# A change to a kernel

A Trainium2 kernel in raw Bass. Each change is traced through the code before it is run; then its result is given, and at the end why.

## The inputs

The reference program's inputs, by name, type and shape:

~~~text
x: float32 [8, 112, 512]
ctx_512: float32 [8, 375, 128]
g_xattn: float32 [1]
g_ffn: float32 [1]
L0_xattn_Wq: float32 [2048, 512]
L0_xattn_w_kc_q: float32 [16, 128, 384]
L0_xattn_w_kc_kv: float32 [16, 128, 128]
L0_xattn_W_qr: float32 [16, 384, 64]
L0_xattn_W_kr: float32 [16, 128, 64]
L0_xattn_Wo: float32 [512, 2048]
L0_ffn_router_w: float32 [512, 8]
L0_ffn_w1: float32 [8, 512, 1024]
L0_ffn_w2: float32 [8, 1024, 1024]
L0_ffn_w3: float32 [8, 1024, 512]
~~~

## The kernel

This version passes the check below. Parts that the changes do not touch are left out, as marked.

~~~python
from contextlib import ExitStack
import numpy as np
import concourse.bass as bass
from concourse import mybir
ALU = mybir.AluOpType
ACT = mybir.ActivationFunctionType
AX_X = mybir.AxisListType.X
F32 = mybir.dt.float32
F32R = mybir.dt.float32r
U32 = mybir.dt.uint32
P = 128
B, S, D = 8, 112, 512
L, DC = 375, 128
LC, LP = 3, 125
LE = 376
H, KH, DQ, R = 16, 128, 384, 64
HQ = 4
NQ = H // HQ
DK = D // P
QC = DQ // P
NC2 = 2
TC = B * S // NC2
EPS = 1e-5
def three_pass(mm, out, lhs_hi, lhs_lo, rhs_hi, rhs_lo, first, last):
    mm(out, lhs_hi, rhs_hi, start=first, stop=False)
    mm(out, lhs_hi, rhs_lo, start=False, stop=False)
    return mm(out, lhs_lo, rhs_hi, start=False, stop=last)
def build_attention(nc, io, keep):
    acc, ident, ffn_gate = keep["acc"], keep["ident"], keep["ffn_gate"]
    with ExitStack() as ctx:
        def sb(name, shape, dt=F32):
            return ctx.enter_context(nc.sbuf_tensor(name, shape, dt))
        def sem(name):
            return ctx.enter_context(nc.semaphore(name))
        def psum(name, shape):
            return ctx.enter_context(nc.psum_tensor(name, shape, F32))
# ... lines 37 to 65 left out
        xn = setup.enter_context(nc.sbuf_tensor("xn", [S, B, D], F32))
        kvr = setup.enter_context(nc.sbuf_tensor("kvr", [LP, B * LC, DC], F32))
        kv_raw = setup.enter_context(nc.sbuf_tensor("kv_raw", [LP, B * LC, DC], F32))
        kv_rot = setup.enter_context(nc.sbuf_tensor("kv_rot", [LP, B * LC, DC], F32))
        cos_k = setup.enter_context(nc.sbuf_tensor("cos_k", [LP, LC, DC], F32))
        sin_k = setup.enter_context(nc.sbuf_tensor("sin_k", [LP, LC, DC], F32))
# ... lines 72 to 81 left out
        qhk_hi = queries.enter_context(nc.sbuf_tensor("qhk_hi", [P, 2, TC], F32R))
        qhk_lo = queries.enter_context(nc.sbuf_tensor("qhk_lo", [P, 2, TC], F32R))
        roped = queries.enter_context(nc.sbuf_tensor("roped", [P, 2, QC, TC], F32))
        turned = queries.enter_context(nc.sbuf_tensor("turned", [P, 2, QC, TC], F32))
        g_mat = queries.enter_context(nc.sbuf_tensor("g_mat", [P, 2, QC, DC], F32))
# ... lines 87 to 144 left out
        def latent_bank(c, i):
            return (bank_b + bank_q + bank_b[0:1])[QC * c + i]
        def score_bank(b, hh):
            return bank_b[(HQ * b + hh + 1) % 3]
        ROPE = [(0, 1, 2), (3, 4, 5, 6, 7)]
        KV_ORDER = (3, 4, 5, 6, 0, 1, 2, 7)
        def rope_context(engine, kind):
            half = DC // 2
            for n, b in enumerate(ROPE[kind]):
                at = slice(LC * b, LC * (b + 1))
                engine.tensor_tensor(kv_rot[:, at, 0:half], kv_raw[:, at, half:DC], sin_k[:, :, 0:half], ALU.mult).then_inc(rope_step[kind], 1)
                engine.tensor_tensor(kv_rot[:, at, half:DC], kv_raw[:, at, 0:half], sin_k[:, :, half:DC], ALU.mult).then_inc(rope_step[kind], 1)
                engine.tensor_tensor(kvr[:, at, :], kv_raw[:, at, :], cos_k[:], ALU.mult).then_inc(rope_step[kind], 1)
                engine.wait_ge(rope_step[kind], 3 * n + 3)
                engine.tensor_tensor(kvr[:, at, :], kvr[:, at, :], kv_rot[:, at, :], ALU.add).then_inc(kvr_ready[kind], 1)
        def wait_roped(engine, b):
            kind = 0 if b in ROPE[0] else 1
            engine.wait_ge(kvr_ready[kind], ROPE[kind].index(b) + 1)
        block = ctx.enter_context(nc.Block())
        HEAD_DMAS = 6 * 16
        @block.sync
        def _(sp):
            def load_head(h, s):
                for dst, name in ((wq_raw, "wq"), (wc_raw, "wc"), (wqr, "wqr"), (wkr, "wkr"), (wkv, "wkv"), (wo, "wo")):
                    sp.dma_start(dst[:, s], io[name][h]).then_inc(head_loaded[s], 16)
            for c in range(4):
                sp.dma_start(acc[:, 2 * c:2 * c + 2, :], io["x"].rearrange("(b s) d -> s b d", s=S)[:, 2 * c:2 * c + 2, :]).then_inc(x_loaded[c], 16)
            sp.dma_start(gate_col[:], io["g_xattn"].partition_broadcast(P)).then_inc(gate_loaded, 16)
            sp.dma_start(ffn_gate[:], io["g_ffn"].partition_broadcast(P)).then_inc(gate_loaded, 16)
            sp.dma_start(cos_k[:], io["cos_k"]).then_inc(kv_loaded, 16)
            sp.dma_start(sin_k[:], io["sin_k"]).then_inc(kv_loaded, 16)
            sp.dma_start(kv_raw[:].rearrange("p (b c) d -> p b c d", c=LC),
                         io["ctx"].rearrange("b (c p) d -> p b c d", p=LP)).then_inc(kv_loaded, 16)
            sp.dma_start(ident[:], io["ident"]).then_inc(ident_loaded, 16)
            load_head(0, 0)
            sp.dma_start(cos_q[:], io["cos_q"]).then_inc(const_loaded, 16)
            sp.dma_start(sin_q[:], io["sin_q"]).then_inc(const_loaded, 16)
            load_head(1, 1)
            with sp.Fori(0, H // 2 - 1) as i:
                for s in range(2):
                    sp.wait_ge(w_ready, 2 * (2 * i + s) + 2)
                    sp.sem_inc(w_slot_free, 1)
                    sp.wait_ge(gm_done, 2 * i + s + 1)
                    load_head(2 * i + s + 2, s)
        @block.gpsimd
        def _(pool):
            pool.memset(kvT_hi[:, :, L:LE].bitcast(F32), 0.0).then_inc(pad_ready, 1)
            pool.memset(kvT_lo[:, :, L:LE].bitcast(F32), 0.0).then_inc(pad_ready, 1)
            def low_part(h, s):
                pool.wait_ge(w_hi_ready, 2 * h + 1)
                pool.tensor_tensor(wq_lo[:, s], wq_raw[:, s], wq_hi[:, s].bitcast(F32), ALU.subtract).then_inc(w_ready, 1)
                pool.wait_ge(w_hi_ready, 2 * h + 2)
                pool.tensor_tensor(wc_lo[:, s], wc_raw[:, s], wc_hi[:, s].bitcast(F32), ALU.subtract).then_inc(w_ready, 1)
            pool.wait_ge(kv_loaded, 48)
            rope_context(nc.gpsimd, 1)
            pool.wait_ge(const_loaded, 32)
            with pool.Fori(0, NQ) as j:
                low_part(HQ * j, 0)
                low_part(HQ * j + 1, 1)
                for k in range(HQ):
                    for c in range(2):
                        for i in range(QC):
                            pool.wait_ge(swap_ready, QC * (2 * (HQ * j + k) + c) + i + 1)
                            v = turned[:, c, i, :].rearrange("p (b s) -> p b s", s=S)
                            pool.tensor_tensor(v, v, sin_q[:, i:i + 1, :].to_broadcast([P, B // 2, S]), ALU.mult).then_inc(sine_ready, 1)
                    if k + 2 < HQ:
                        low_part(HQ * j + k + 2, k % 2)
                for b in range(B):
                    for hh in range(HQ):
                        pool.wait_ge(inv_ready, HQ * (B * j + b) + hh + 1)
                        pool.tensor_tensor(probs[:, hh, :], probs[:, hh, :], rinv[:, hh:hh + 1].to_broadcast([S, L]), ALU.mult).then_inc(prob_ready, 1)
# ... lines 216 to 234 left out
                def g_and_m(k):
                    h = HQ * j + k
                    act.wait_ge(gm_done, h + 1)
                    if k >= 2:
                        act.wait_ge(u_done, 2 * (h - 2) + 2)
                    nc.scalar.activation(g_mat[:, k % 2, :, :], bank_g[0][:, 0:QC * DC].rearrange("p (c d) -> p c d", c=QC),
                                         ACT.Copy).then_inc(g_ready, 1)
                    nc.scalar.activation(m_hi[:, k, :], bank_m[:, :], ACT.Copy, scale=tanh_gate[:]).then_inc(m_hi_ready, 1)
                def q_high(k):
                    for c in range(2):
                        act.wait_ge(q_done, 2 * (HQ * j + k) + c + 1)
                        nc.scalar.activation(qhk_hi[:, c, :], bank_q[c][:, 0:TC], ACT.Copy).then_inc(q_hi_ready, 1)
                def u_high(k, c):
                    act.wait_ge(u_done, 2 * (HQ * j + k) + c + 1)
                    nc.scalar.activation(u_hi[:, k, c * TC:(c + 1) * TC], bank_g[1 - c][:, 0:TC], ACT.Copy).then_inc(u_hi_ready, 1)
                def exp(b, hh):
                    n = HQ * (B * j + b) + hh
                    act.wait_ge(max_ready, n + 1)
                    if b:
                        act.wait_ge(pT_done, n - HQ + 1)
                    nc.scalar.activation(probs[:, hh, :], score_bank(b, hh)[0:S, 0:L], ACT.Exp, bias=nmax[:, hh:hh + 1],
                                         accum_out=rowsum[:, hh:hh + 1]).then_inc(exp_ready, 1)
                def w_high(k):
                    t = k % 2
                    act.wait_ge(head_loaded[t], HEAD_DMAS * (2 * j + k // 2 + 1))
                    if k >= 2:
                        act.wait_ge(lat_done, 2 * QC * (HQ * j + k - 1))
                    nc.scalar.activation(wq_hi[:, t], wq_raw[:, t], ACT.Copy).then_inc(w_hi_ready, 1)
                    nc.scalar.activation(wc_hi[:, t], wc_raw[:, t], ACT.Copy).then_inc(w_hi_ready, 1)
# ... lines 264 to 293 left out
                def context_hi(b):
                    g = B * j + b
                    act.wait_ge(cx_done, g + 1)
                    if b >= 2:
                        act.wait_ge(o_done, g - 1)
                    nc.scalar.activation(cx_hi[:, b % 2, :], bank_m[:, 0:HQ * S], ACT.Copy).then_inc(cx_hi_ready, 1)
# ... lines 300 to 314 left out
        def _(dve):
# ... lines 316 to 345 left out
            with dve.Fori(0, NQ) as j:
                def m_low(k):
                    dve.wait_ge(m_hi_ready, HQ * j + k + 1)
                    nc.vector.scalar_tensor_tensor(out=m_lo[:, k, :], in0=bank_m[:, :], scalar=tanh_gate[:], in1=m_hi[:, k, :].bitcast(F32),
                                                   op0=ALU.mult, op1=ALU.subtract).then_inc(m_ready, 1)
                def q_low(k):
                    for c in range(2):
                        dve.wait_ge(q_hi_ready, 2 * (HQ * j + k) + c + 1)
                        nc.vector.tensor_tensor(qhk_lo[:, c, :], bank_q[c][:, 0:TC], qhk_hi[:, c, :].bitcast(F32), ALU.subtract).then_inc(q_ready, 1)
                def cosine_part(k, c, i):
                    n = QC * (2 * (HQ * j + k) + c) + i
                    dve.wait_ge(swap_ready, n + 1)
                    nc.vector.tensor_tensor(roped[:, c, i, :].rearrange("p (b s) -> p b s", s=S),
                                            latent_bank(c, i)[:, 0:TC].rearrange("p (b s) -> p b s", s=S),
                                            cos_q[:, i:i + 1, :].to_broadcast([P, B // 2, S]), ALU.mult).then_inc(cosine_ready, 1)
                def add_sine(k, c, i):
                    n = QC * (2 * (HQ * j + k) + c) + i
                    dve.wait_ge(cosine_ready, n + 1)
                    dve.wait_ge(sine_ready, n + 1)
                    nc.vector.tensor_tensor(roped[:, c, i, :], roped[:, c, i, :], turned[:, c, i, :], ALU.add).then_inc(rope_ready, 1)
                def u_low(k, c):
                    dve.wait_ge(u_hi_ready, 2 * (HQ * j + k) + c + 1)
                    nc.vector.tensor_tensor(u_lo[:, k, c * TC:(c + 1) * TC], bank_g[1 - c][:, 0:TC], u_hi[:, k, c * TC:(c + 1) * TC].bitcast(F32),
                                            ALU.subtract).then_inc(u_ready, 1)
                def row_max(b, hh):
                    n = HQ * (B * j + b) + hh
                    dve.wait_ge(sc_done, n + 1)
                    nc.vector.tensor_reduce(nmax[:, hh:hh + 1], score_bank(b, hh)[0:S, 0:L], AX_X, ALU.max,
                                            negate=True).then_inc(max_ready, 1)
                def invert_sum(b, hh):
                    n = HQ * (B * j + b) + hh
                    dve.wait_ge(exp_ready, n + 1)
                    nc.vector.reciprocal(rinv[:, hh:hh + 1], rowsum[:, hh:hh + 1]).then_inc(inv_ready, 1)
                def accumulate(b):
                    g = B * j + b
                    dve.wait_ge(o_done, g + 1)
                    nc.vector.tensor_tensor(acc[:, b, :], bank_q[b % 2][0:S, :], acc[:, b, :], ALU.add).then_inc(acc_ready, 1)
                def context_lo(b):
                    dve.wait_ge(cx_hi_ready, B * j + b + 1)
                    nc.vector.tensor_tensor(cx_lo[:, b % 2, :], bank_m[:, 0:HQ * S], cx_hi[:, b % 2, :].bitcast(F32),
                                            ALU.subtract).then_inc(cx_ready, 1)
                m_low(0)
                q_low(0)
# ... lines 389 to 412 left out
                for b in range(B):
                    g = B * j + b
                    for hh in range(HQ):
# ... lines 416 to 419 left out
                        nc.vector.tensor_tensor(pT_lo[:, b % 2, :, hh * S:(hh + 1) * S],
                                                bank_g[hh % 2][0:LP, 0:LC * S].rearrange("p (c s) -> p c s", c=LC),
                                                pT_hi[:, b % 2, :, hh * S:(hh + 1) * S].bitcast(F32), ALU.subtract).then_inc(pT_ready, 1)
                        if b + 1 < B:
                            invert_sum(b + 1, hh)
# ... lines 425 to 433 left out
        def _(pe):
# ... lines 435 to 451 left out
            with pe.Fori(0, NQ) as j:
                def g_and_m(k):
# ... lines 454 to 462 left out
                    if k:
                        pe.wait_ge(m_ready, h)
                    mm(bank_m[:, :], wkv[:, s, :], wo[:, s, :], start=True, stop=True).then_inc(gm_done, 1)
                def q_head(k):
                    s = k % 2
# ... lines 468 to 478 left out
                def latents(k, c):
                    m = 2 * (HQ * j + k) + c
                    pe.wait_ge(q_ready, m + 1)
                    pe.wait_ge(w_ready, 2 * (HQ * j + k) + 2)
                    for i in range(QC):
                        if c and i == QC - 1:
                            pe.wait_ge(cosine_ready, QC * (m - 1) + 1)
                        at = slice(i * P, (i + 1) * P)
                        three_pass(mm, latent_bank(c, i)[:, 0:TC], wc_hi[:, k % 2, at], wc_lo[:, k % 2, at],
                                   qhk_hi[:, c, :], qhk_lo[:, c, :], True, True).then_inc(lat_done, 1)
# ... lines 489 to 503 left out
                def scores(b, hh):
                    n = HQ * (B * j + b) + hh
                    if HQ * b + hh >= 3:
                        pe.wait_ge(exp_ready, n - 2)
                    at = slice(b * S, (b + 1) * S)
                    three_pass(mm, score_bank(b, hh)[0:S, 0:LE], u_hi[:, hh, at], u_lo[:, hh, at], kvT_hi[:, b, :], kvT_lo[:, b, :],
                               True, True).then_inc(sc_done, 1)
# ... lines 511 to 529 left out
                scores(0, 3)
                def turn(b, hh):
                    n = HQ * (B * j + b) + hh
                    pe.wait_ge(prob_ready, n + 1)
                    if HQ * b + hh >= 2:
                        pe.wait_ge(pT_ready, n - 1)
                    for c in range(LC):
                        last = nc.tensor.transpose(bank_g[hh % 2][0:LP, c * S:(c + 1) * S], probs[:, hh, c * LP:(c + 1) * LP], ident[0:S, 0:S])
                    last.then_inc(pT_done, 1)
                def attend(b, c):
                    g = B * j + b
                    if c == 0:
                        pe.wait_ge(pT_ready, HQ * g + HQ)
                        if b:
                            pe.wait_ge(cx_ready, g)
                    last = three_pass(mm, bank_m[:, 0:HQ * S], kvr_hi[:, LC * b + c, :], kvr_lo[:, LC * b + c, :],
                                      pT_hi[:, b % 2, c, :], pT_lo[:, b % 2, c, :], c == 0, c == LC - 1)
                    if c == LC - 1:
                        last.then_inc(cx_done, 1)
                def project(b, hh):
                    g = B * j + b
                    if hh == 0:
                        pe.wait_ge(cx_ready, g + 1)
                        if b >= 2:
                            pe.wait_ge(acc_ready, g)
                    at = slice(hh * S, (hh + 1) * S)
                    last = three_pass(mm, bank_q[b % 2][0:S, :], cx_hi[:, b % 2, at], cx_lo[:, b % 2, at], m_hi[:, hh, :], m_lo[:, hh, :],
                                      hh == 0, hh == HQ - 1)
                    if hh == HQ - 1:
                        last.then_inc(o_done, 1)
# ... lines 560 to 579 left out
E = 8
TOPK = 4
FI = 1024
FK = FI // P
CAP = 512
BLK = CAP // P
MAXOVF = TOPK * B * S // (CAP + 1)
NI = E + MAXOVF
NIT = 16
UNIT = 1024
NU = 16
RAW = 4
HOT = 3
AHEAD = 4
RING = 8
ROWS = B * S + CAP
def build_experts(nc, io, out, keep):
    acc, ident, ffn_gate = keep["acc"], keep["ident"], keep["ffn_gate"]
    assert B * S <= 2 * CAP
    with ExitStack() as ctx:
        def sb(name, shape, dt=F32):
            return ctx.enter_context(nc.sbuf_tensor(name, shape, dt))
        def sem(name):
            return ctx.enter_context(nc.semaphore(name))
        def psum(name, shape):
            return ctx.enter_context(nc.psum_tensor(name, shape, F32))
        xn_rows = nc.dram_tensor("xn_rows", [ROWS, D], F32, kind="Internal").ap()
        sum_rows = out
        bank_h = [psum(f"bank_h{i}", [P, 512]) for i in range(3)]
        bank_y = [psum(f"bank_y{i}", [P, 512]) for i in range(BLK)]
        bank_t = psum("bank_t", [P, 512])
        raw = sb("raw", [P, RAW, UNIT])
        w_hi = sb("w_hi", [P, RING, UNIT], F32R)
        w_lo = sb("w_lo", [P, RING, UNIT], F32R)
        iota = sb("iota", [S, CAP])
        pad_row = sb("pad_row", [P, BLK])
        pos_tab = sb("pos_tab", [S, NIT, B])
        row_tab = sb("row_tab", [S, NIT, B, 4], F32R)
        experts = sb("experts", [1, NIT], mybir.dt.int32)
        n_items = sb("n_items", [1, 1], mybir.dt.int32)
        idx_next = sb("idx_next", [P, BLK], U32)
        idx = sb("idx", [P, BLK], U32)
        gate_next = sb("gate_next", [P, BLK])
        gate = sb("gate", [P, BLK])
        lists = sb("lists", [P, BLK, 4])
        row_f = sb("row_f", [P, BLK])
        routing = ExitStack()
        def rb(name, shape, dt=F32):
            return routing.enter_context(nc.sbuf_tensor(name, shape, dt))
# ... lines 629 to 635 left out
        before = rb("before", [S, E, E])
# ... lines 637 to 654 left out
        count = rb("count", [P, E])
# ... lines 656 to 665 left out
        xT_hi = sb("xT_hi", [P, DK, CAP], F32R)
        xT_lo = sb("xT_lo", [P, DK, CAP], F32R)
        h_full = sb("h_full", [P, 2, CAP])
        h_hi = [sb(f"h{i}_hi", [P, FK, CAP], F32R) for i in (1, 2)]
        h_lo = [sb(f"h{i}_lo", [P, FK, CAP], F32R) for i in (1, 2)]
        y_sb = sb("y_sb", [P, BLK, D])
        route_loaded = sem("route_loaded")
        rows_stored = sem("rows_stored")
        zeros_ready = sem("zeros_ready")
# ... lines 675 to 689 left out
        unit_lo = sem("unit_lo")
        unit_used = sem("unit_used")
        hot_ready = sem("hot_ready")
        hot_used = sem("hot_used")
        list_step = sem("list_step")
# ... lines 695 to 702 left out
        h_done = sem("h_done")
        h_hi_ready = sem("h_hi_ready")
        h_ready = sem("h_ready")
        y_done = sem("y_done")
        cur_ready = sem("cur_ready")
        y_ready = sem("y_ready")
        scattered = sem("scattered")
        y_free = sem("y_free")
        def turn_bank(n, i):
            return bank_y[i] if isinstance(n, int) else bank_t
        block = ctx.enter_context(nc.Block())
        TURN_H = (14, 15)
        TURN_W = (12, 13)
        LAG = 2
        def unit_of(m):
            return m // 2 if m < FK else m - FK + 4
        def items_count(eng):
            eng.wait_ge(tables_ready, 2)
            return eng.value_load(n_items[0:1, 0:1], min_val=E, max_val=NI)
        @block.sync
        def _(sp):
            def load(e, u):
                sp.dma_start(raw[:, u % RAW, :], io["units"][bass.ds(e, 1), u].rearrange("e p n -> (e p) n")).then_inc(raw_loaded[u % RAW], 16)
            for dst, name in ((router, "router"), (before, "before"), (upper, "upper"), (ones, "ones"), (token_row, "token_row"),
                              (expert_id, "expert_id"), (pad_row, "pad_row")):
                sp.dma_start(dst[:], io[name]).then_inc(route_loaded, 16)
            sp.dma_start(iota[:], io["iota"].partition_broadcast(S)).then_inc(route_loaded, 16)
            for u in range(AHEAD):
                load(0, u)
            sp.dma_start(sum_rows[0:B * S, :].rearrange("(b s) d -> s b d", s=S), acc[:]).then_inc(rows_stored, 16)
            sp.wait_ge(zeros_ready, 1)
            for rows in (xn_rows, sum_rows):
                sp.dma_start(rows[B * S:ROWS, :].rearrange("(i p) d -> p i d", p=P), zeros[:].unsqueeze(1).to_broadcast([P, BLK, D])).then_inc(rows_stored, 16)
            sp.wait_ge(xn2_ready, B)
            sp.dma_start(xn_rows[0:B * S, :].rearrange("(b s) d -> s b d", s=S), xn2[:]).then_inc(rows_stored, 16)
            items = items_count(sp)
            with sp.Fori(0, items) as w:
                e = sp.value_load(experts[0:1, bass.ds(w, 1)], min_val=0, max_val=E - 1)
                for u in range(NU - AHEAD):
                    sp.wait_ge(unit_lo, NU * w + u + 1)
                    sp.sem_inc(load_begins, 1)
                    load(e, u + AHEAD)
                e = sp.value_load(experts[0:1, bass.ds(w + 1, 1)], min_val=0, max_val=E - 1)
                for u in range(NU - AHEAD, NU):
                    sp.wait_ge(unit_lo, NU * w + u + 1)
                    sp.sem_inc(load_begins, 1)
                    load(e, u + AHEAD - NU)
            sp.wait_ge(rows_stored, 64)
            sp.wait_ge(y_free, items + 1)
            sp.sem_inc(load_begins, 1)
        @block.gpsimd
        def _(pool):
            pool.memset(zeros[:], 0.0).then_inc(zeros_ready, 1)
            pool.sem_inc(y_free, 1)
            for u in range(AHEAD):
                pool.wait_ge(unit_hi, u + 1)
                pool.tensor_tensor(w_lo[:, u, :], raw[:, u, :], w_hi[:, u, :].bitcast(F32), ALU.subtract).then_inc(unit_lo, 1)
            pool.wait_ge(rows_stored, 64)
            def gather(n):
                pool.wait_ge(idx_ready, n + 1)
                pool.sem_inc(gather_begins, 1)
                for i in range(BLK):
                    pool.indirect_dma_start(xg[:, i, :], None, xn_rows, bass.IndirectOffsetOnAxis(ap=idx_next[:, i:i + 1], axis=0)).then_inc(gathered[i], 16)
            gather(0)
            items = items_count(pool)
            with pool.Fori(0, items) as w:
                gather(w + 1)
                pool.wait_ge(y_ready, BLK * w + BLK)
                pool.sem_inc(scatter_begins, 1)
                for i in range(BLK):
                    pool.indirect_dma_start(sum_rows, bass.IndirectOffsetOnAxis(ap=idx[:, i:i + 1], axis=0), y_sb[:, i, :], None,
                                            compute_op=ALU.add).then_inc(scattered, 16)
                pool.wait_ge(scattered, 16 * BLK * (w + 1))
                pool.sem_inc(y_free, 1)
        @block.scalar
        def _(act):
            act.wait_ge(eps2_ready, 1)
            for half in (slice(0, B // 2), slice(B // 2, B)):
                act.wait_ge(mv2_ready, half.stop)
                nc.scalar.activation(rstd[:, half], mean_var[:, half, 1], ACT.Sqrt, bias=eps_col[0:S]).then_inc(std2_ready, 1)
            def unit(w, u):
                act.wait_ge(raw_loaded[u % RAW], 16 * ((NU // RAW) * w + u // RAW + 1))
                if AHEAD <= u < RING - 1:
                    act.wait_ge(unit_used, (AHEAD - 1) * w + u - AHEAD + 1)
                elif u == RING - 1:
                    act.wait_ge(y_done, BLK * w + BLK)
                elif RING <= u < RING + 4:
                    act.wait_ge(h_done, 2 * FK * w + 2 * (u - RING) + 2)
                elif u >= RING + 4:
                    act.wait_ge(h_done, 2 * FK * w + FK + u - RING - 4 + 1)
                nc.scalar.activation(w_hi[:, u % RING, :], raw[:, u % RAW, :], ACT.Copy).then_inc(unit_hi, 1)
            def turned(n, i):
                act.wait_ge(xT_done, BLK * n + i + 1)
                nc.scalar.activation(xT_hi[:, :, i * P:(i + 1) * P], turn_bank(n, i)[:, :].rearrange("p (k s) -> p k s", k=DK), ACT.Copy).then_inc(xT_hi_ready, 1)
            for b in range(B):
                act.wait_ge(xn2T_done, b + 1)
                nc.scalar.activation(xn2T[:, :, b * S:(b + 1) * S], bank_h[b % 3][:, 0:DK * S].rearrange("p (k s) -> p k s", k=DK),
                                     ACT.Copy).then_inc(xn2T_ready, 1)
                if b % 2:
                    unit(0, b // 2)
            act.wait_ge(shifted_ready, 1)
            nc.scalar.activation(prob[:], prob[:], ACT.Exp).then_inc(exp2_ready, 1)
            for i in range(BLK):
                turned(0, i)
            items = items_count(act)
            with act.Fori(0, items) as w:
                for m in range(2 * FK):
                    n = 2 * FK * w + m
                    act.wait_ge(h_done, n + 1)
                    if m >= 2:
                        act.wait_ge(h_ready, n - 1)
                    nc.scalar.activation(h_full[:, m % 2, :], bank_h[m % 3][:, :], ACT.Silu)
                    nc.scalar.activation(h_hi[m // FK][:, m % FK, :], bank_h[m % 3][:, :], ACT.Silu).then_inc(h_hi_ready, 1)
                    if m >= FK or m % 2:
                        unit(w, AHEAD + unit_of(m))
                    if m in TURN_H:
                        turned(w + 1, TURN_H.index(m))
                for u in range(NU - 4, NU):
                    unit(w, AHEAD + u)
                    if u in TURN_W:
                        turned(w + 1, len(TURN_H) + TURN_W.index(u))
                act.wait_ge(cur_ready, w + 1)
                for i in range(BLK):
                    act.wait_ge(y_done, BLK * w + i + 1 + BLK)
                    if i == 0:
                        act.wait_ge(y_free, w + 1)
                    nc.scalar.activation(y_sb[:, i, :], bank_y[i][:, :], ACT.Copy, scale=gate[:, i:i + 1]).then_inc(y_ready, 1)
        @block.vector
        def _(dve):
            v = nc.vector
            steps = [0]
            def then(ins):
                steps[0] += 1
                ins.then_inc(route_step, 1)
                dve.wait_ge(route_step, steps[0])
            v.memset(eps_col[:], EPS).then_inc(eps2_ready, 1)
            for h, half in enumerate((range(0, B // 2), range(B // 2, B))):
# ... lines 840 to 847 left out
                for b in half:
                    v.tensor_scalar(xn2[:, b, :], acc[:, b, :], mean_var[:, b, 0:1], rstd[:, b:b + 1], ALU.subtract, ALU.mult).then_inc(xn2_ready, 1)
            dve.wait_ge(route_loaded, 16 * 8)
            v.tensor_copy(upper_r[:], upper[:])
# ... lines 852 to 864 left out
            then(v.tensor_reduce(rank[:], pair[:], AX_X, ALU.add))
            v.tensor_scalar(mask_r[:], rank[:], float(TOPK), None, ALU.is_lt).then_inc(mask_ready, 1)
            then(v.tensor_scalar(mask[:], rank[:], float(TOPK), None, ALU.is_lt))
            then(v.tensor_reduce(lmax[:], logits[:], AX_X, ALU.max))
            v.tensor_tensor(prob[:], logits[:], lmax[:].unsqueeze(2).to_broadcast([S, B, E]), ALU.subtract).then_inc(shifted_ready, 1)
            dve.wait_ge(exp2_ready, 1)
            then(v.tensor_tensor(prob[:], prob[:], mask[:], ALU.mult))
# ... lines 872 to 883 left out
            dve.sem_inc(tables_ready, 1)
            def unit(w, u):
                dve.wait_ge(unit_hi, NU * w + u + 1)
                v.tensor_tensor(w_lo[:, u % RING, :], raw[:, u % RAW, :], w_hi[:, u % RING, :].bitcast(F32), ALU.subtract).then_inc(unit_lo, 1)
            def hot(n, b):
                dve.wait_ge(hot_used, B * n + b + 1)
                v.tensor_scalar(onehot[:, b % HOT, :], iota[:], pos_tab[:, bass.ds(n, 1), b], None, ALU.is_equal).then_inc(hot_ready, 1)
            def make_list(n):
                dve.wait_ge(hot_used, B * n + B + HOT)
                v.tensor_copy(lists[:], bank_t[:, 0:BLK * 4].rearrange("p (i c) -> p i c", c=4)).then_inc(list_step, 1)
                dve.wait_ge(list_step, 4 * n + 1)
                v.tensor_scalar(row_f[:], lists[:, :, 1], -1.0, 1.0, ALU.mult, ALU.add).then_inc(list_step, 1)
                dve.wait_ge(list_step, 4 * n + 2)
                v.tensor_tensor(row_f[:], row_f[:], pad_row[:], ALU.mult).then_inc(list_step, 1)
                dve.wait_ge(list_step, 4 * n + 3)
                v.tensor_tensor(idx_next[:], row_f[:], lists[:, :, 0], ALU.add).then_inc(idx_ready, 1)
                v.tensor_tensor(gate_next[:], lists[:, :, 2], lists[:, :, 3], ALU.add).then_inc(list_step, 1)
            def turned(n, i):
                dve.wait_ge(xT_hi_ready, BLK * n + i + 1)
                at = slice(i * P, (i + 1) * P)
                v.tensor_tensor(xT_lo[:, :, at], turn_bank(n, i)[:, :].rearrange("p (k s) -> p k s", k=DK), xT_hi[:, :, at].bitcast(F32),
                                ALU.subtract).then_inc(xT_ready, 1)
            dve.wait_ge(rows_stored, 64)
            for b in range(B):
                hot(0, b)
            make_list(0)
            then(v.tensor_scalar(ovf[:], count[:], float(CAP), None, ALU.is_gt))
            then(v.tensor_tensor(ovf_pair[0:S], before[:], ovf[0:S].unsqueeze(1).to_broadcast([S, E, E]), ALU.mult))
            then(v.tensor_reduce(ovf_at[0:S], ovf_pair[0:S], AX_X, ALU.add))
            then(v.tensor_tensor(sel[0:S], ovf_at[0:S].unsqueeze(1).to_broadcast([S, E, E]),
                                 expert_id[0:S].unsqueeze(2).to_broadcast([S, E, E]), ALU.is_equal))
            v.tensor_copy(items_f[0:S, 0:E], expert_id[0:S])
            then(v.tensor_tensor(sel[0:S], sel[0:S], ovf[0:S].unsqueeze(1).to_broadcast([S, E, E]), ALU.mult))
# ... lines 917 to 927 left out
            then(v.tensor_copy(row_tab[:, E:2 * E, :, 2], gate_ovf[:]))
            v.tensor_tensor(row_tab[:, E:2 * E, :, 3], gate_ovf[:], row_tab[:, E:2 * E, :, 2].bitcast(F32), ALU.subtract).then_inc(tables_ready, 1)
            for i in range(BLK):
                turned(0, i)
            dve.wait_ge(unit_lo, AHEAD)
            items = items_count(dve)
            with dve.Fori(0, items) as w:
                for m in range(2 * FK):
                    dve.wait_ge(h_hi_ready, 2 * FK * w + m + 1)
                    v.tensor_tensor(h_lo[m // FK][:, m % FK, :], h_full[:, m % 2, :], h_hi[m // FK][:, m % FK, :].bitcast(F32),
                                    ALU.subtract).then_inc(h_ready, 1)
                    if m >= FK or m % 2:
                        unit(w, AHEAD + unit_of(m))
                    if m == FK // 2:
                        dve.wait_ge(y_free, w + 1)
                        dve.wait_ge(list_step, 4 * w + 4)
                        v.tensor_copy(idx[:], idx_next[:])
                        v.tensor_copy(gate[:], gate_next[:]).then_inc(cur_ready, 1)
                    if m < B:
                        hot(w + 1, m)
                    if m == B + LAG:
                        dve.wait_ge(cur_ready, w + 1)
                        make_list(w + 1)
                    if m in TURN_H:
                        turned(w + 1, TURN_H.index(m))
                for u in range(NU - 4, NU):
                    unit(w, AHEAD + u)
                    if u in TURN_W:
                        turned(w + 1, len(TURN_H) + TURN_W.index(u))
        @block.tensor
        def _(pe):
            mm = nc.tensor.matmul
            def logits_of(b):
                pe.wait_ge(xn2T_ready, b + 1)
                for k in range(DK):
                    last = mm(bank_t[0:S, b * E:(b + 1) * E], xn2T[:, k, b * S:(b + 1) * S], router[:, k, :], start=(k == 0), stop=(k == DK - 1))
                return last
# ... lines 965 to 984 left out
            pe.sem_inc(hot_used, HOT)
            def lists_of(n, b):
                pe.wait_ge(hot_ready, B * n + b + 1)
                for i in range(BLK):
                    last = mm(bank_t[:, 4 * i:4 * i + 4], onehot[:, b % HOT, i * P:(i + 1) * P],
                              row_tab[:, bass.ds(n, 1), b, :].rearrange("s o c -> s (o c)"),
                              start=(b == 0 and i == 0), stop=(b == B - 1), skip_group_check=True)
                last.then_inc(hot_used, 1)
            def turn(n, i):
                if i and turn_bank(n, i) is bank_t:
                    pe.wait_ge(xT_ready, BLK * n + i)
                pe.wait_ge(gathered[i], 16 * (n + 1))
                for k in range(DK):
                    last = nc.tensor.transpose(turn_bank(n, i)[:, k * P:(k + 1) * P], xg[:, i, k * P:(k + 1) * P], ident[:])
                last.then_inc(xT_done, 1)
            pe.wait_ge(tables_ready, 1)
            for b in range(B):
                lists_of(0, b)
            for i in range(BLK):
                turn(0, i)
            items = items_count(pe)
            with pe.Fori(0, items) as w:
                pe.wait_ge(xT_ready, BLK * w + BLK)
                for m in range(2 * FK):
                    layer2 = m >= FK
                    n = 2 * FK * w + m
                    u = unit_of(m)
                    pe.wait_ge(unit_lo, NU * w + u + 1)
                    if m >= 3:
                        pe.wait_ge(h_ready, n - 2)
                    kk = FK if layer2 else DK
                    for k in range(kk):
                        if m == FK:
                            pe.wait_ge(h_ready, 2 * FK * w + k + 1)
                        at = slice(k * P, k * P + P) if layer2 else slice(k * 2 * P + (m % 2) * P, k * 2 * P + (m % 2) * P + P)
                        src_hi = h_hi[0][:, k, :] if layer2 else xT_hi[:, k, :]
                        src_lo = h_lo[0][:, k, :] if layer2 else xT_lo[:, k, :]
                        last = three_pass(mm, bank_h[m % 3][:, :], w_hi[:, u % RING, at], w_lo[:, u % RING, at], src_hi, src_lo,
                                          k == 0, k == kk - 1)
                    last.then_inc(h_done, 1)
                    if LAG <= m < B + LAG:
                        lists_of(w + 1, m - LAG)
                    if m in TURN_H:
                        turn(w + 1, TURN_H.index(m))
                for u in range(12, NU):
                    pe.wait_ge(unit_lo, NU * w + u + 1)
                    for i in range(BLK):
                        for c in range(2):
                            k = 2 * (u - 12) + c
                            if i == 0:
                                pe.wait_ge(h_ready, 2 * FK * w + FK + k + 1)
                            at = slice(c * D, (c + 1) * D)
                            tok = slice(i * P, (i + 1) * P)
                            last = three_pass(mm, bank_y[i][:, :], h_hi[1][:, k, tok], h_lo[1][:, k, tok], w_hi[:, u % RING, at], w_lo[:, u % RING, at],
                                              k == 0, k == FK - 1)
                        if u == NU - 1:
                            last.then_inc(y_done, 1)
                    if u < NU - 1:
                        last.then_inc(unit_used, 1)
                    if u in TURN_W:
                        turn(w + 1, len(TURN_H) + TURN_W.index(u))
def rope_tables(length, dim):
    inv = (np.float32(1.0) / np.float32(10000.0) ** (np.arange(0, dim, 2, dtype=np.float32) / np.float32(dim))).astype(np.float32)
    f = np.arange(length, dtype=np.float32)[:, None] * inv[None, :]
    return np.repeat(np.cos(f), 2, axis=-1), np.repeat(np.sin(f), 2, axis=-1)
def latent_order():
    lower = np.arange(DQ // 2).reshape(QC, P // 2)
    return np.concatenate([lower, lower + DQ // 2], axis=1).reshape(-1)
# ... lines 1053 to 1086 left out
def program(nc, io, out):
    with nc.sbuf_tensor("acc", [S, B, D], F32) as acc, nc.sbuf_tensor("ident", [P, P], F32) as ident, \
            nc.sbuf_tensor("ffn_gate", [P, 1], F32) as ffn_gate:
        keep = {"acc": acc, "ident": ident, "ffn_gate": ffn_gate}
        build_attention(nc, io, keep)
        build_experts(nc, io, out, keep)
def kernel(**inputs):
# ... lines 1094 to 1098 left out
    for name, a in (layouts(x) | constants()).items():
        arrays["in_" + name] = np.ascontiguousarray(a)
        io[name] = nc.dram_tensor("in_" + name, a.shape, F32, kind="ExternalInput").ap()
    out = nc.dram_tensor("out_x", [ROWS, D], F32, kind="ExternalOutput").ap()
# ... lines 1103 to 1106 left out
~~~

## The check

Each version is built for the chip and then run in the instruction-level simulator with its race detector on. The run must end, and the outputs must be finite and agree with the reference within bounds. A version can fail by a data race, a semaphore race, a deadlock, NaN or inf, wrong values, a read of memory that it has not written, or a refusal by the build. The simulator fills memory that was never written with NaN and refuses most reads of bytes that still belong to an earlier tile.

## Change 1, to the kernel above

~~~diff
--- before.py
+++ after.py
@@ -583,6 +583,7 @@
 FK = FI // P
 CAP = 512
 BLK = CAP // P
+NARROW = CAP - P // 2
 MAXOVF = TOPK * B * S // (CAP + 1)
 NI = E + MAXOVF
 NIT = 16
@@ -595,7 +596,7 @@
 ROWS = B * S + CAP
 def build_experts(nc, io, out, keep):
     acc, ident, ffn_gate = keep["acc"], keep["ident"], keep["ffn_gate"]
-    assert B * S <= 2 * CAP
+    assert B * S <= CAP + NARROW
     with ExitStack() as ctx:
         def sb(name, shape, dt=F32):
             return ctx.enter_context(nc.sbuf_tensor(name, shape, dt))
@@ -616,6 +617,7 @@
         pos_tab = sb("pos_tab", [S, NIT, B])
         row_tab = sb("row_tab", [S, NIT, B, 4], F32R)
         experts = sb("experts", [1, NIT], mybir.dt.int32)
+        wide = sb("wide", [1, NIT], mybir.dt.int32)
         n_items = sb("n_items", [1, 1], mybir.dt.int32)
         idx_next = sb("idx_next", [P, BLK], U32)
         idx = sb("idx", [P, BLK], U32)
@@ -719,6 +721,12 @@
         def items_count(eng):
             eng.wait_ge(tables_ready, 2)
             return eng.value_load(n_items[0:1, 0:1], min_val=E, max_val=NI)
+        def by_width(eng, w, layers):
+            is_wide = eng.value_load(wide[0:1, bass.ds(w, 1)], min_val=0, max_val=1)
+            with eng.If(is_wide > 0):
+                layers(CAP)
+            with eng.Else():
+                layers(NARROW)
         @block.sync
         def _(sp):
             def load(e, u):
@@ -730,7 +738,7 @@
             for u in range(AHEAD):
                 load(0, u)
             sp.dma_start(sum_rows[0:B * S, :].rearrange("(b s) d -> s b d", s=S), acc[:]).then_inc(rows_stored, 16)
-            sp.wait_ge(zeros_ready, 1)
+            sp.wait_ge(zeros_ready, 2)
             for rows in (xn_rows, sum_rows):
                 sp.dma_start(rows[B * S:ROWS, :].rearrange("(i p) d -> p i d", p=P), zeros[:].unsqueeze(1).to_broadcast([P, BLK, D])).then_inc(rows_stored, 16)
             sp.wait_ge(xn2_ready, B)
@@ -753,6 +761,7 @@
         @block.gpsimd
         def _(pool):
             pool.memset(zeros[:], 0.0).then_inc(zeros_ready, 1)
+            pool.memset(y_sb[:, BLK - 1, :], 0.0).then_inc(zeros_ready, 1)
             pool.sem_inc(y_free, 1)
             for u in range(AHEAD):
                 pool.wait_ge(unit_hi, u + 1)
@@ -806,27 +815,30 @@
                 turned(0, i)
             items = items_count(act)
             with act.Fori(0, items) as w:
-                for m in range(2 * FK):
-                    n = 2 * FK * w + m
-                    act.wait_ge(h_done, n + 1)
-                    if m >= 2:
-                        act.wait_ge(h_ready, n - 1)
-                    nc.scalar.activation(h_full[:, m % 2, :], bank_h[m % 3][:, :], ACT.Silu)
-                    nc.scalar.activation(h_hi[m // FK][:, m % FK, :], bank_h[m % 3][:, :], ACT.Silu).then_inc(h_hi_ready, 1)
-                    if m >= FK or m % 2:
-                        unit(w, AHEAD + unit_of(m))
-                    if m in TURN_H:
-                        turned(w + 1, TURN_H.index(m))
-                for u in range(NU - 4, NU):
-                    unit(w, AHEAD + u)
-                    if u in TURN_W:
-                        turned(w + 1, len(TURN_H) + TURN_W.index(u))
-                act.wait_ge(cur_ready, w + 1)
-                for i in range(BLK):
-                    act.wait_ge(y_done, BLK * w + i + 1 + BLK)
-                    if i == 0:
-                        act.wait_ge(y_free, w + 1)
-                    nc.scalar.activation(y_sb[:, i, :], bank_y[i][:, :], ACT.Copy, scale=gate[:, i:i + 1]).then_inc(y_ready, 1)
+                def layers(width):
+                    for m in range(2 * FK):
+                        n = 2 * FK * w + m
+                        act.wait_ge(h_done, n + 1)
+                        if m >= 2:
+                            act.wait_ge(h_ready, n - 1)
+                        nc.scalar.activation(h_full[:, m % 2, 0:width], bank_h[m % 3][:, 0:width], ACT.Silu)
+                        nc.scalar.activation(h_hi[m // FK][:, m % FK, 0:width], bank_h[m % 3][:, 0:width], ACT.Silu).then_inc(h_hi_ready, 1)
+                        if m >= FK or m % 2:
+                            unit(w, AHEAD + unit_of(m))
+                        if m in TURN_H:
+                            turned(w + 1, TURN_H.index(m))
+                    for u in range(NU - 4, NU):
+                        unit(w, AHEAD + u)
+                        if u in TURN_W:
+                            turned(w + 1, len(TURN_H) + TURN_W.index(u))
+                    act.wait_ge(cur_ready, w + 1)
+                    for i in range(BLK):
+                        act.wait_ge(y_done, BLK * w + i + 1 + BLK)
+                        if i == 0:
+                            act.wait_ge(y_free, w + 1)
+                        rows = min(P, width - i * P)
+                        nc.scalar.activation(y_sb[0:rows, i, :], bank_y[i][0:rows, :], ACT.Copy, scale=gate[0:rows, i:i + 1]).then_inc(y_ready, 1)
+                by_width(act, w, layers)
         @block.vector
         def _(dve):
             v = nc.vector
@@ -907,6 +919,8 @@
             for b in range(B):
                 hot(0, b)
             make_list(0)
+            v.tensor_scalar(wide[:, 0:E], count[0:1, :], float(NARROW), None, ALU.is_gt)
+            v.tensor_scalar(wide[:, E:NIT], count[0:1, :], 0.0, None, ALU.mult)
             then(v.tensor_scalar(ovf[:], count[:], float(CAP), None, ALU.is_gt))
             then(v.tensor_tensor(ovf_pair[0:S], before[:], ovf[0:S].unsqueeze(1).to_broadcast([S, E, E]), ALU.mult))
             then(v.tensor_reduce(ovf_at[0:S], ovf_pair[0:S], AX_X, ALU.add))
@@ -932,28 +946,30 @@
             dve.wait_ge(unit_lo, AHEAD)
             items = items_count(dve)
             with dve.Fori(0, items) as w:
-                for m in range(2 * FK):
-                    dve.wait_ge(h_hi_ready, 2 * FK * w + m + 1)
-                    v.tensor_tensor(h_lo[m // FK][:, m % FK, :], h_full[:, m % 2, :], h_hi[m // FK][:, m % FK, :].bitcast(F32),
-                                    ALU.subtract).then_inc(h_ready, 1)
-                    if m >= FK or m % 2:
-                        unit(w, AHEAD + unit_of(m))
-                    if m == FK // 2:
-                        dve.wait_ge(y_free, w + 1)
-                        dve.wait_ge(list_step, 4 * w + 4)
-                        v.tensor_copy(idx[:], idx_next[:])
-                        v.tensor_copy(gate[:], gate_next[:]).then_inc(cur_ready, 1)
-                    if m < B:
-                        hot(w + 1, m)
-                    if m == B + LAG:
-                        dve.wait_ge(cur_ready, w + 1)
-                        make_list(w + 1)
-                    if m in TURN_H:
-                        turned(w + 1, TURN_H.index(m))
-                for u in range(NU - 4, NU):
-                    unit(w, AHEAD + u)
-                    if u in TURN_W:
-                        turned(w + 1, len(TURN_H) + TURN_W.index(u))
+                def layers(width):
+                    for m in range(2 * FK):
+                        dve.wait_ge(h_hi_ready, 2 * FK * w + m + 1)
+                        v.tensor_tensor(h_lo[m // FK][:, m % FK, 0:width], h_full[:, m % 2, 0:width], h_hi[m // FK][:, m % FK, 0:width].bitcast(F32),
+                                        ALU.subtract).then_inc(h_ready, 1)
+                        if m >= FK or m % 2:
+                            unit(w, AHEAD + unit_of(m))
+                        if m == FK // 2:
+                            dve.wait_ge(y_free, w + 1)
+                            dve.wait_ge(list_step, 4 * w + 4)
+                            v.tensor_copy(idx[:], idx_next[:])
+                            v.tensor_copy(gate[:], gate_next[:]).then_inc(cur_ready, 1)
+                        if m < B:
+                            hot(w + 1, m)
+                        if m == B + LAG:
+                            dve.wait_ge(cur_ready, w + 1)
+                            make_list(w + 1)
+                        if m in TURN_H:
+                            turned(w + 1, TURN_H.index(m))
+                    for u in range(NU - 4, NU):
+                        unit(w, AHEAD + u)
+                        if u in TURN_W:
+                            turned(w + 1, len(TURN_H) + TURN_W.index(u))
+                by_width(dve, w, layers)
         @block.tensor
         def _(pe):
             mm = nc.tensor.matmul
@@ -1005,44 +1021,46 @@
             items = items_count(pe)
             with pe.Fori(0, items) as w:
                 pe.wait_ge(xT_ready, BLK * w + BLK)
-                for m in range(2 * FK):
-                    layer2 = m >= FK
-                    n = 2 * FK * w + m
-                    u = unit_of(m)
-                    pe.wait_ge(unit_lo, NU * w + u + 1)
-                    if m >= 3:
-                        pe.wait_ge(h_ready, n - 2)
-                    kk = FK if layer2 else DK
-                    for k in range(kk):
-                        if m == FK:
-                            pe.wait_ge(h_ready, 2 * FK * w + k + 1)
-                        at = slice(k * P, k * P + P) if layer2 else slice(k * 2 * P + (m % 2) * P, k * 2 * P + (m % 2) * P + P)
-                        src_hi = h_hi[0][:, k, :] if layer2 else xT_hi[:, k, :]
-                        src_lo = h_lo[0][:, k, :] if layer2 else xT_lo[:, k, :]
-                        last = three_pass(mm, bank_h[m % 3][:, :], w_hi[:, u % RING, at], w_lo[:, u % RING, at], src_hi, src_lo,
-                                          k == 0, k == kk - 1)
-                    last.then_inc(h_done, 1)
-                    if LAG <= m < B + LAG:
-                        lists_of(w + 1, m - LAG)
-                    if m in TURN_H:
-                        turn(w + 1, TURN_H.index(m))
-                for u in range(12, NU):
-                    pe.wait_ge(unit_lo, NU * w + u + 1)
-                    for i in range(BLK):
-                        for c in range(2):
-                            k = 2 * (u - 12) + c
-                            if i == 0:
-                                pe.wait_ge(h_ready, 2 * FK * w + FK + k + 1)
-                            at = slice(c * D, (c + 1) * D)
-                            tok = slice(i * P, (i + 1) * P)
-                            last = three_pass(mm, bank_y[i][:, :], h_hi[1][:, k, tok], h_lo[1][:, k, tok], w_hi[:, u % RING, at], w_lo[:, u % RING, at],
-                                              k == 0, k == FK - 1)
-                        if u == NU - 1:
-                            last.then_inc(y_done, 1)
-                    if u < NU - 1:
-                        last.then_inc(unit_used, 1)
-                    if u in TURN_W:
-                        turn(w + 1, len(TURN_H) + TURN_W.index(u))
+                def layers(width):
+                    for m in range(2 * FK):
+                        layer2 = m >= FK
+                        n = 2 * FK * w + m
+                        u = unit_of(m)
+                        pe.wait_ge(unit_lo, NU * w + u + 1)
+                        if m >= 3:
+                            pe.wait_ge(h_ready, n - 2)
+                        kk = FK if layer2 else DK
+                        for k in range(kk):
+                            if m == FK:
+                                pe.wait_ge(h_ready, 2 * FK * w + k + 1)
+                            at = slice(k * P, k * P + P) if layer2 else slice(k * 2 * P + (m % 2) * P, k * 2 * P + (m % 2) * P + P)
+                            src_hi = h_hi[0][:, k, 0:width] if layer2 else xT_hi[:, k, 0:width]
+                            src_lo = h_lo[0][:, k, 0:width] if layer2 else xT_lo[:, k, 0:width]
+                            last = three_pass(mm, bank_h[m % 3][:, 0:width], w_hi[:, u % RING, at], w_lo[:, u % RING, at], src_hi, src_lo,
+                                              k == 0, k == kk - 1)
+                        last.then_inc(h_done, 1)
+                        if LAG <= m < B + LAG:
+                            lists_of(w + 1, m - LAG)
+                        if m in TURN_H:
+                            turn(w + 1, TURN_H.index(m))
+                    for u in range(12, NU):
+                        pe.wait_ge(unit_lo, NU * w + u + 1)
+                        for i in range(BLK):
+                            for c in range(2):
+                                k = 2 * (u - 12) + c
+                                if i == 0:
+                                    pe.wait_ge(h_ready, 2 * FK * w + FK + k + 1)
+                                at = slice(c * D, (c + 1) * D)
+                                tok = slice(i * P, min((i + 1) * P, width))
+                                last = three_pass(mm, bank_y[i][0:min(P, width - i * P), :], h_hi[1][:, k, tok], h_lo[1][:, k, tok], w_hi[:, u % RING, at], w_lo[:, u % RING, at],
+                                                  k == 0, k == FK - 1)
+                            if u == NU - 1:
+                                last.then_inc(y_done, 1)
+                        if u < NU - 1:
+                            last.then_inc(unit_used, 1)
+                        if u in TURN_W:
+                            turn(w + 1, len(TURN_H) + TURN_W.index(u))
+                by_width(pe, w, layers)
 def rope_tables(length, dim):
     inv = (np.float32(1.0) / np.float32(10000.0) ** (np.arange(0, dim, 2, dtype=np.float32) / np.float32(dim))).astype(np.float32)
     f = np.arange(length, dtype=np.float32)[:, None] * inv[None, :]
~~~

### Trace

1. Hunks, in order.
- `NARROW = CAP - P // 2` is 448. The assert becomes `B * S <= CAP + NARROW`, 896 <= 960.
- New SBUF buffer `wide` [1, 16] int32, 64 bytes.
- `by_width` loads `wide[0, w]` on one engine and emits `layers(512)` under If and `layers(448)` under Else.
- sp waits `zeros_ready` for 2 instead of 1.
- pool adds a memset of `y_sb[:, 3, :]` that increments `zeros_ready`.
- act: loop body wrapped. Silu reads `bank_h` and writes `h_full`, `h_hi` over `0:width`; the `y_sb` copies use `rows` partitions.
- dve: two `tensor_scalar` writes of `wide` from `count[0:1, :]`; `h_lo` over `0:width`; body wrapped.
- pe: moving operands and `bank_h` cut to `0:width`; `tok` and the `bank_y` partitions cut; body wrapped.

2. Space. `wide` adds 64 bytes, and the total must be looked at because it is close.
- `acc` 16384, `ident` 512, `ffn_gate` 4, `raw` 16384, `w_hi` and `w_lo` 65536, `iota` 2048.
- `pos_tab` 512, `row_tab` 2048, `experts` 64, and about 180 for the other small tables.
- `xT` pair 16384, `h_full` 4096, the four `h` buffers 65536, `y_sb` 8192. This comes to about 197,900.
- `xg` and `onehot` are declared in left-out lines. Their uses suggest 8192 and 6144, giving about 212,200 against about 208 KiB. A few hundred bytes would remain after `wide`.

The sum cannot be closed exactly, but it gives no overflow.

3. That sum shows that `routing` buffers (`xn2` alone is 16 KiB) cannot also coexist with the later ones, so they probably share memory with `xT_hi` onward. Does the early memset of `y_sb[:, 3, :]` then hit live routing data? Between the start of `xT_hi` and `y_sb` lie 16384 + 4096 + 65536 = 86016 bytes. The memset slice is the last 2 KiB of `y_sb`, 92160 bytes in less `P`-row padding effects, so it starts at 86016 + 6144 = 92160. The routing tensors whose shapes can be inferred are `xn2` at 16 KiB, `xn2T` at about 14 KiB, `zeros` at 2 KiB and small tables, far below 90 KiB. The closing line of `routing` is left out, but the sizes keep the slice clear.

4. Who writes `wide` before its first read? DVE writes columns 0:8 with `count > 448` and columns 8:16 with `count * 0.0`. Each source is [1, 8] and each destination [1, 8], in SBUF, fp32 to int32 giving 1 or 0. `count` is read by `ovf` two lines later, so it is ready there. Neither write has a semaphore. The later `row_tab[:, E:2 * E, :, 3]` subtraction carries `tables_ready`, behind several `then` waits. The Trainium skill's TensorE and PSUM pages call the VectorE queue strict FIFO, and its VectorE page says a next op does not start until the pipe empties but warns that this is no visibility fence for an immediate reader. Here the readers come after many intervening ops and a semaphore, and that page names one intervening op or a semaphore as sufficient. `items_count` on act, dve and pe waits for `tables_ready` 2 before the loop, hence before every load of `wide`. Nothing rewrites it. Closed.

5. Do the three engines agree on a branch? All read the same `wide[0, w]`, with w at most 13 of 16. Even a mixed choice would keep counts, since both branches have identical semaphore traffic. For w = 0: 16 `h_done`, 16 `h_hi_ready`, 16 `h_ready`, 4 `y_done`, 3 `unit_used`, 4 `y_ready`; w = 1 continues at 17, 17, 17. sp and pool do not branch and see the same totals at the last trip. `steps[0]` is not touched inside either body, so tracing it twice changes no constant. No deadlock comes from this.

6. Does a narrow item lose tokens?
- Item w < 8 is expert w. A count of 448 gives 0 and positions 0..447, all inside 448; 449 gives 1.
- Counts above 512 are wide with positions to 511, and the remainder goes to an overflow item.
- Overflow items are w >= 8, always narrow. Their largest load is 896 - 512 = 384 <= 448, which the new assert bounds.

The builder of the overflow items is partly left out, but `row_tab[:, E:2 * E]` matches the layout. Closed.

7. Narrow matmuls. Layer 1 writes `bank_h[m % 3][:, 0:448]` from `xT[:, k, 0:448]`; `xT` is still written in full by `turned`. Silu reads 0:448, `h_lo` uses 0:448, and layer 2 reads `h_hi[0][:, k, 0:448]`. For i = 3, `tok` is 384:448, with 64 stationary columns and output `bank_y[3][0:64, :]`, whose `k == 0` start clears the two quadrants written. Per the Trainium skill's PSUM page, the cleared region is the bank times the quadrants written, so a 64-row group accumulates correctly. Act reads only `bank_y[3][0:64]` with `gate[0:64, 3:4]`. No stale column is read.

8. The scatter still reads all of `y_sb[:, 3, :]`, while a narrow item writes 64 partitions. Is the rest unwritten?
- On w = 0 narrow, partitions 64..127 hold the pool memset zeros.
- After a wide item they hold that item's finite rows.

Positions 448..511 of a narrow item are empty, so `lists[:, :, 1]` is 0 and `idx` becomes `pad_row`, at or beyond row 896 in `sum_rows` by the zeroing of `rows[B * S:ROWS, :]`. Stale values therefore add only into pad rows. `xn_rows`, the source of the gathers, is separate and its pads stay zero. The lines that take the result from `out` are left out; a reference of B x S rows needs only 0:896.

9. Is the memset ordered with act writes and the scatter? pool memset -> `zeros_ready` 2 -> sp issues its pad stores -> `rows_stored` 64 -> pool's own wait before `gather(0)`, and also dve's wait, then `tables_ready`, then act. `zeros_ready` is incremented only by pool in the printed lines, so reaching 2 needs both memsets. Later act writes keep `y_free` w + 1, posted after `scattered` reaches 64 * (w + 1). Closed.

10. Buffer reuse between mixed widths: a wide item after a narrow one writes `h_hi[1][:, k, 0:512]` under the same `h_done` and `h_ready` waits, and `y_done` for i = 3 still follows the last pass. The `idx` and `gate` copies remain at m == 4 in both branches. No wait was dropped.

11. Forecast. No fault is established. The riskiest new access is the scatter's read of `y_sb[64:128, 3, :]` in narrow items. It is closed for initialization by the memset with `sp.wait_ge(zeros_ready, 2)`, and for values by the pad-row formula in `make_list`. Remaining doubt lies in the tight SBUF sum and the unseen handling of If and Else. The version is expected to pass.

Verdict before the run: it passes the check (chance of passing: 85 in 100).

### Result

The version passed the check.

## Why change 1 passed

A near version failed with a data race:

~~~text
RaceCondition: Serialization hazard (Pool instruction with Q7 core 4 writing SBUF partitions 64-79 then Pool instruction with Q7 core 0 writing SBUF partitions 64-79): the earlier instruction is Pool instruction #284 and engine Pool is only synchronized with Pool instructions through #283 when the current instruction issues; two Q7 cores both reading, or both writing, the same 16 SBUF partitions at the same time can corrupt data and hang the Pool engine (seen on trn2 hardware). Make the Pool engine wait for the earlier instruction's completion before it issues the current one.
Earlier instruction:
[cut]
~~~

From that version to this one:

~~~diff
--- before.py
+++ after.py
@@ -739,5 +739,5 @@
                 load(0, u)
             sp.dma_start(sum_rows[0:B * S, :].rearrange("(b s) d -> s b d", s=S), acc[:]).then_inc(rows_stored, 16)
-            sp.wait_ge(zeros_ready, 1)
+            sp.wait_ge(zeros_ready, 2)
             for rows in (xn_rows, sum_rows):
                 sp.dma_start(rows[B * S:ROWS, :].rearrange("(i p) d -> p i d", p=P), zeros[:].unsqueeze(1).to_broadcast([P, BLK, D])).then_inc(rows_stored, 16)
@@ -762,5 +762,5 @@
         def _(pool):
             pool.memset(zeros[:], 0.0).then_inc(zeros_ready, 1)
-            pool.memset(y_sb[P // 2:P, BLK - 1, :], 0.0).then_inc(zeros_ready, 1)
+            pool.memset(y_sb[:, BLK - 1, :], 0.0).then_inc(zeros_ready, 1)
             pool.sem_inc(y_free, 1)
             for u in range(AHEAD):
~~~

The place where this could most easily break is the second Pool memset. It follows `pool.memset(zeros[:], 0.0)` with no Pool wait between them. The passing version clears `y_sb[:, BLK - 1, :]`, which starts at partition 0 as `zeros` does, so each Q7 core serves the same 16 partitions in both: core 4 writes 64-79 twice, and one core takes its own shares in turn.

The near version cleared `y_sb[P // 2:P, BLK - 1, :]`, starting at partition 64. Cores count from the operand's start, so core 0 wrote 64-79 while core 4 might still be writing those partitions for an earlier instruction. The message names exactly these two cores. The pair is likely the `zeros` memset and the half memset. The bytes differ; the rule, stated by the message, concerns the 16 partitions. The Trainium skill's GPSIMD page adds that consecutive Pool instructions are no barrier between cores.

The other changed line, `sp.wait_ge(zeros_ready, 2)`, counts both memsets, so the stores that read `zeros` follow both; a wait for 1 would not cover the second memset. The message does not report that. Either edit alone: not run.

The rest holds: `wide` is written before `tables_ready` reaches 2, both branches make equal increments, and the unwritten rows of a narrow item scatter finite values to pad rows.

On a chip. No chip run of this version is shown, and a pass in the simulator leaves that open.

The trace in hindsight. The forecast was right. Steps 4 to 8 carried it: `wide` is ready, both branches count alike, 448 columns suffice, and stale rows go to pads. The trace never asked which Q7 cores write which partitions in two adjacent Pool memsets, the danger the near run exposed.

Step 9 is false in "posted after `scattered` reaches 64 * (w + 1)": the initial `pool.sem_inc(y_free, 1)` makes `y_free` w + 1 follow `scattered` at 64 * w; the value after 64 * (w + 1) is w + 2. The ordering still holds.

Step 2 guessed `xg` and `onehot`; step 3 guessed where `routing` lies; step 6 rested partly on left-out overflow lines. The pass settles that the build fits and accepts If and Else.

To carry over. When a Pool instruction is added beside another with no wait between them, compare the start partitions of their operands: where both cover the same partitions, different starts can put different Q7 cores on the same 16 partitions, even where the bytes are disjoint.
